# A change to a kernel

A Trainium2 kernel in raw Bass. Each change is traced through the code before it is run; then its result is given, and at the end why.

## The inputs

The reference program's inputs, by name, type and shape:

~~~text
L0_attn_hidden_states: float32 [4, 2048, 256]
L0_attn_Wq: float32 [256, 256]
L0_attn_bq: float32 [256]
L0_attn_Wk: float32 [256, 256]
L0_attn_bk: float32 [256]
L0_attn_Wv: float32 [256, 256]
L0_attn_bv: float32 [256]
L0_attn_Wproj: float32 [16, 256]
L0_attn_log_bandwidth: float32 [16]
L0_ffn_gate_w: float32 [256, 64]
L0_ffn_shared_gate_w: float32 [256, 1]
L0_ffn_shared_gate_up_w: float32 [256, 1024]
L0_ffn_shared_down_w: float32 [512, 256]
L0_ffn_expert_gate_up_w: float32 [64, 256, 256]
L0_ffn_expert_down_w: float32 [64, 128, 256]
~~~

## The kernel

This version passes the check below. Parts that the changes do not touch are left out, as marked.

~~~python
import itertools
import concourse.bass as bass
from concourse import mybir
from contextlib import ExitStack
fp32 = mybir.dt.float32
u32 = mybir.dt.uint32
i32 = mybir.dt.int32
ALU = mybir.AluOpType
ACT = mybir.ActivationFunctionType
AX = mybir.AxisListType
NB, NT, C, H, D = 4, 2048, 256, 16, 16
KB = NT // 128
NE, CAP, TOPK = 64, 128, 8
NI, NS = 128, 512
TOK = NB * NT
NTILE = TOK // 128
NZB = 6
NTB = 8
VW = KB * C + 16
SLOTS = 256
WEIGHTS = {"fst": 10, "fn": 7, "xT": 7, "v": 7, "z": 8, "zT": 3, "cst": 10, "cn": 7, "xst": 10, "hn": 7, "hT": 7, "lg": 4,
           "rm": 15, "re": 8, "sc": 14, "sm": 9, "gu": 7, "dn": 8}
# ... lines 23 to 39 left out
def view(a, offset, dims):
    return bass.AP(a.tensor, a.offset + offset, [list(a.ap[0])] + [list(d) for d in dims])
def rows_at(blk):
    return 8 + 12 * blk
def rest_at(blk):
    return 60 + 48 * blk
def front_at(f, blk):
    return 2 + 86 * (f - 1) + 10 * blk
def z_at(f, tt):
    return front_at(f, 3) + 20 + 2 * tt
def timetable(b):
    pe, dv, ac, sy = [], [], [], []
# ... lines 52 to 91 left out
        sy += [(204 + 4 * kb, "vl", b + 1, kb) for kb in range(KB)]
    for n in range(NZB, NB * H):
        if (n - NZB) // H == b:
            s = 64 * ((n - NZB) % H // 4) + 61 + (n - NZB) % 4
            sy += [(s, "zb", n)]
    if b == 0:
        sy += [(12 + 14 * i, "zero", i) for i in range(NTILE // 4)]
    key = lambda e: e[0]
    return sorted(pe, key=key), sorted(dv, key=key), sorted(ac, key=key), sorted(sy, key=key)
def bank_uses():
    use, fills = {}, [0] * 8
    def take(unit, k):
        use[unit] = (k, fills[k])
        fills[k] += 1
    ring = 0
    for unit in front0_order():
        take(unit, ring % 7)
        ring += 1
    for q in range(16):
        for nn in range(4):
            take(("q", q, nn), nn)
        for t in range(4):
            take(("qt", q, t), 7)
    ring = 0
    for b in range(NB):
        for e in timetable(b)[0]:
            if e[1] == "z" and e[3] or e[1] == "lg" and e[4]:
                continue
            take({"z": e[1:3], "lg": e[1:4]}.get(e[1], e[1:]), 4 + ring % 3)
            ring += 1
    for unit in tail_order():
        take(unit, 4 + ring % 3)
        ring += 1
    take(("pv",), 7)
    for g in range(8):
        for i in range(2):
            take(("pk", g, i), 7)
    for n in range(NE):
        take(("et", n), n % 2)
        take(("eg", n), 2)
        take(("ed", n), 3)
    return use, fills
def fused_units():
    return [("M", p, hh, cc, tq) for tq in range(4) for p in range(2) for hh in range(2) for cc in range(2)]
def front0_order():
    m = fused_units()
    x = [[("xT", 0, k, 0), ("xT", 0, k, 1)] for k in range(4)]
    o = m[0:12] + x[0] + m[12:16] + x[1] + m[16:22] + x[2] + m[22:28] + x[3] + m[28:32]
    return o + [("bias",), ("z", 0), ("v", 0, 0, 0), ("v", 0, 0, 1), ("zT", 0)] + [("v", 0, k, i) for k in range(1, 4) for i in range(2)]
def gate_units(b, k):
    return [("gu", b, k, m, up) for m in range(4) for up in range(2)]
def tail_first():
    b = NB - 1
    o = [("hT", b, 0, 0), ("hT", b, 0, 1), ("hT", b, 1, 0), ("hT", b, 1, 1), ("lg", b, 0)]
    o += [("hT", b, 2, 0), ("hT", b, 2, 1), ("lg", b, 1), ("hT", b, 3, 0), ("hT", b, 3, 1), ("lg", b, 2), ("lg", b, 3)]
    g = gate_units(b, 0)
    o += g[0:4] + [("mT", b, 0)] + g[4:6] + [("mT", b, 1)] + g[6:8] + [("mT", b, 2)]
    return o + [("mT", b, 3), ("dn", b, 0, 0), ("dn", b, 0, 1)]
def tail_shared():
    b = NB - 1
    o = []
    for k in range(1, 4):
        o += gate_units(b, k) + [("dn", b, k, 0), ("dn", b, k, 1)]
    return o
def shared_in_step(n):
    o = tail_shared()
    return o[2 * (n + 1):2 * (n + 1) + 2]
def slots_in_step(n):
    if n % 8 == 3 and n // 8 + 2 < 8:
        return n // 8 + 2
    return None
def tail_order():
    o = tail_first() + [("fs", 0, 0), ("fs", 0, 1), ("fs", 1, 0), ("fs", 1, 1)]
    for n in range(-1, NE + 1):
        g = slots_in_step(n)
        if g is not None:
            o += [("fs", g, 0), ("fs", g, 1)]
        o += shared_in_step(n)
    return o
class Pace:
    def __init__(self, entries):
        self.entries, self.at = entries, 0
    def due(self, slot):
        o = []
        while self.at < len(self.entries) and self.entries[self.at][0] <= slot:
            o.append(self.entries[self.at][1:])
            self.at += 1
        return o
class Count:
    def __init__(self):
        self.n = 0
    def up(self, k=1):
        self.n += k
        return self.n
def build(nc, x, Wq, bq, Wk, bk, WvT, bv, WpT, lbw, gates_w, sgu_w, sdn_w, egu_w, edn_w, out):
    with ExitStack() as ctx:
        pe, act, dve, pool, sp = nc.tensor, nc.scalar, nc.vector, nc.gpsimd, nc.sync
        def sb(name, shape, dt=fp32):
            return ctx.enter_context(nc.sbuf_tensor(name, shape, dt))
        def dram(name, shape):
            return nc.dram_tensor(name, shape, fp32, kind="Internal").ap()
        def sem(name):
            return ctx.enter_context(nc.semaphore(name))
        ZQ = dram("zq_rows", (NB, H, H, 128))
        VD = dram("v_rows", (TOK, C))
        MD = dram("fused_w", (16, 128, 1024))
        XH = dram("h_rows", (TOK + 128, C + NE))
        X1 = dram("x1_rows", (TOK, C))
        Y = [dram(f"y_rows{i}", (TOK + 128, C)) for i in range(2)]
        CUM = dram("cum_rows", (NE, NTILE, 128))
        TB = sb("TB", [128, NTB * NT])
        ZB = sb("ZB", [128, NZB * NT])
        V = sb("V", [128, VW])
        ctxn = sb("ctxn", [128, KB, C])
        scr = sb("scr", [128, 4608])
        XF = sb("XF", [128, 2, NT])
# ... lines 208 to 227 left out
        rs = [sb(f"rs{i}", [128, 4]) for i in range(5)]
        zero = sb("zero", [128, 256])
# ... lines 230 to 233 left out
        ps = [ctx.enter_context(nc.psum_tensor(f"ps{i}", [128, 512], fp32)) for i in range(8)]
        full = [sem(f"full{k}") for k in range(8)]
        empty = [sem(f"empty{k}") for k in range(8)]
        use, _ = bank_uses()
# ... lines 238 to 251 left out
        s_xmv, s_xrs, s_h = sem("s_xmv"), sem("s_xrs"), sem("s_h")
        s_omv, s_ors = sem("s_omv"), sem("s_ors")
# ... lines 254 to 256 left out
        q_x1 = [sem(f"q_x1{i}") for i in range(4)]
        q_h = [sem(f"q_h{i}") for i in range(4)]
        q_zq, q_y, q_zy = sem("q_zq"), sem("q_y"), sem("q_zy")
# ... lines 260 to 266 left out
        Yv = [y_[0:TOK, :].rearrange("(n i p) c -> n p i c", p=128, i=4) for y_ in Y]
        outv = out.rearrange("b (k i p) c -> (b k) p i c", p=128, i=4)
        T0, S0 = TB[:, 0:1], scr[:, 0:1]
        X0 = XF[:, 0, 0:1]
# ... lines 271 to 276 left out
        BD = view(Z0, 0, [[128, 16], [1, 128]])
        BDsum = view(Z0, 2048, [[1, 128]])
        wqk = [view(Z0, 4096 + 512 * p, [[C, 2], [1, C]]) for p in range(2)]
        def fused_of(tt):
            return view(T0, 1024 * tt, [[512, 2], [1, 512]])
        def fused_piece(unit):
            _, p, hh, cc, tq = unit
            return view(T0, 4096 * tq + 512 * cc + 256 * p + 128 * hh, [[1024, 4], [1, 128]])
        def mbuf(t):
            return view(S0, 1024 * (t % 3), [[512, 2], [1, 512]])
        def x_in(b, k):
            if b == 0:
                return view(ctxn[:, 0, 0:1], 1024 * k, [[512, 2], [256, 2], [1, 256]])
            return view(X0, 512 * k, [[NT, 2], [256, 2], [1, 256]])
        def xT_of(b, k):
            return XF[:, :, 512 * k:512 * k + 512]
        def logits(b, k):
            return view(S0, 260 * k if b == last else 3392, [[NE + 1, 4], [1, NE + 1]])
        def rows4(a):
            return [a[:, i, :] for i in range(4)]
        def x_rows(b, k):
            return [x_in(b, k)[:, i // 2, i % 2, :] for i in range(4)]
        last = NB - 1
        def x_of(b, k):
            return view(T0, 1024 * k, [[256, 4], [1, 256]]) if b == last else view(S0, 1024 * (k % 2), [[256, 4], [1, 256]])
        def x1_of(b, k):
            return x_of(b, k) if b == last else view(S0, 0, [[256, 4], [1, 256]])
        def h_of(b, k):
            return view(T0, 4096 + 1024 * k, [[256, 4], [1, 256]]) if b == last else view(S0, 1024, [[256, 4], [1, 256]])
        def hT_of(b, k):
            return XF[:, :, 512 * k:512 * k + 512] if b == last else view(X0, 1024 * (k % 2), [[512, 2], [1, 512]])
        def before_hT(b, k):
            if b == last:
                return "dn", b - 1, 3, 1
            if k > 1:
                return "gu", b, k - 2, 3, 1
            return ("gu", b - 1, k + 2, 3, 1) if b else ("z", last)
        def act_of(b):
            return view(T0, 0, [[512, 4], [1, 512]]) if b == last else view(X0, 2048, [[512, 4], [1, 512]])
        def y_of(b):
            return view(T0, 2048, [[256, 4], [1, 256]]) if b == last else view(S0, 1024, [[256, 4], [1, 256]])
        def routing(b, k):
            base, o = (T0, 8192 + 1344 * k) if b == last else (S0, 2048)
            b64 = (TB if b == last else scr)[0:NE, 0:1]
            return (view(base, o, [[64, 4], [1, 64]]), view(base, o + 256, [[64, 4], [1, 64]]),
                    view(base, o + 512, [[65, 4], [1, 65]]), view(base, o + 772, [[8, 4], [1, 8]]),
                    view(base, o + 804, [[1, 4]]), view(base, o + 808, [[1, 4]]), view(b64, o + 812, [[1, 512]]))
        def distances(n):
            if n in own:
                return s_dist, sum(i in own for i in range(n + 1))
            return s_abs, sum(i not in own for i in range(n + 1))
        def row_used(o):
            tiles = [256 * (o // H) + 64 * (o % H // 4) + 4 * kb + o % 4 for kb in range(KB)]
            ends = [[n for n in tiles if (n in own) == e][-1:] for e in (False, True)]
            return [distances(n[0]) for n in ends if n]
        def piece_done(t):
            f, tt = t // 16 + 1, t % 16
            if tt == 15:
                k, m = use["z", f]
                return full[k], m + 1
            return s_zm, 15 * (f - 1) + tt + 1
        def tile_used(n):
            if n % 64 == 63:
                k, m = use["q", n // 64, 3]
                return full[k], m + 1
            return s_used, n + 1 - n // 64
        def tile(e):
            return TB[:, (e % NTB) * NT:(e % NTB + 1) * NT]
        def zrow(n):
            return ZB[:, (n % NZB) * NT:(n % NZB + 1) * NT]
        CS = view(ctxn[:, 0, 0:1], 0, [[128, 32], [1, 128]])
# ... lines 348 to 357 left out
        GC = view(E0, 3008, [[128, 4], [1, 128]])
        t2_ = view(E0, 3520, [[128, 4], [1, 128]])
        order = [32 * (g % 2) + 8 * (g // 2) + i for g in range(8) for i in range(8)]
        NX = 6
        AHEAD = NX - 2
        wplace = [view(S0, 1040 + 768 * i, [[1, 768]]) for i in range(4)] + [view(T0, 14720 + 768 * i, [[1, 768]]) for i in range(2)]
        wplace += [view(T0, 3072 + 768 * i, [[1, 768]]) for i in range(6)] + [view(T0, 8192 + 768 * i, [[1, 768]]) for i in range(6)]
        NW = len(wplace)
        q_ew = [sem(f"q_ew{i}") for i in range(NW)]
        q_xe = [sem(f"q_xe{i}") for i in range(NX)]
        q_sc = [sem(f"q_sc{i}") for i in range(2)]
        s_iota, s_shift, s_pick, s_hit, s_idx = (sem(n) for n in ("s_iota", "s_shift", "s_pick", "s_hit", "s_idx"))
        s_es, s_end = sem("s_es"), sem("s_end")
        q_cs, q_px = sem("q_cs"), sem("q_px")
        W1 = TB[:, 0:1]
        WX = 8192
# ... lines 374 to 379 left out
        x1s = [rows4(view(ZB[:, 0:1], 1024 * i, [[256, 4], [1, 256]])) for i in range(8)]
        x1s += [[a[:, :] for a in nzk]]
        x1s += [rows4(view(wsgu[:, 0, 0:1], 1024 * i, [[256, 4], [1, 256]])) for i in range(2)]
        x1s += [rows4(view(wsdn[:, 0, 0:1], 0, [[256, 4], [1, 256]]))]
        x1s += [rows4(view(E0, 1024 * i, [[256, 4], [1, 256]])) for i in range(4)]
        def chain_of(n):
            return n % 2 if n >= 14 else 1
        def added_before(n):
            return sum(chain_of(i) == chain_of(n) for i in range(n))
        NF = 5
        NG = NTILE // 4
        NX1 = 12
        q_f = [sem(f"q_f{i}") for i in range(NG)]
        q_o = sem("q_o")
        s_fs, s_nm, s_fa, s_fo = sem("s_fs"), sem("s_nm"), sem("s_fa"), sem("s_fo")
        yt = [[view(a_, o + 1024 * c, [[256, 4], [1, 256]]) for c in range(2)]
              for a_, o in [(T0, 2048 * i) for i in range(8)] + [(a_, 2048 * i) for a_ in (S0, V[:, 0:1], ctxn[:, 0, 0:1], X0)
                                                                 for i in range(2)]]
        nm = [view(bw[:, 0, 0:1], 4 * i, [[1, 4]]) for i in range(NG)]
        def fetched(n):
            return 48 if n >= NX1 else 32
        def sync_program():
            for k in range(4):
# ... lines 403 to 412 left out
            sp.wait_ge(s_zero, 1)
            sp.dma_start(XH[TOK:TOK + 128, 0:C], zero[:, 0:C]).then_inc(q_zero, 16)
            sp.dma_start(XH[TOK:TOK + 128, C:C + NE], zero[:, 0:NE]).then_inc(q_zero, 16)
            sp.dma_start(Y[0][TOK:TOK + 128, :], zero[:, 0:C]).then_inc(q_zero, 16)
            for tq in range(4):
                for unit in fused_units()[8 * tq:8 * tq + 8]:
                    k, m = use[unit]
                    sp.wait_ge(empty[k], m + 1)
                sp.dma_start(MD[4 * tq:4 * tq + 4].rearrange("t p c -> p t c"),
                             view(T0, 4096 * tq, [[1024, 4], [1, 1024]])).then_inc(q_ms[tq], 16)
            sync_stage("zq", 0)
            for n in range(NZB):
# ... lines 425 to 430 left out
        def sync_stage(what, b, k=0, i=0):
# ... lines 432 to 435 left out
                    for w in row_used(o):
                        sp.wait_ge(*w)
                sp.wait_ge(q_zq, 32 * (src_b + 1))
                src = bass.AP(ZQ.tensor, ZQ[src_b].offset + g * NT, [[0, 128], [1, NT]])
                sp.dma_start(zrow(n), src).then_inc(q_zb[n % NZB], 16)
            elif what == "zero":
                sp.dma_start(Yv[1][b], view(zero[:, 0:1], 0, [[0, 4], [1, 256]])).then_inc(q_zy, 16)
            elif what == "x":
                kk, m = use["v", 0, 3, 1] if b == 1 else use["z", b - 1]
                sp.wait_ge(full[kk], m + 1)
                for i in range(2):
                    sp.dma_start(x_in(b, k)[:, i], xT_v[b, k][:, 2 * i:2 * i + 2, :]).then_inc(q_x[k], 16)
            elif what == "zq":
# ... lines 449 to 468 left out
            elif what == "a":
                if b == last:
                    sp.wait_ge(*tile_used(1023))
                elif k > 1:
                    sp.wait_ge(q_x1[k - 2], 16 * (b + 1))
                elif b == 0:
                    kk, m = use["z", last]
                    sp.wait_ge(full[kk], m + 1)
                elif k:
                    sp.wait_ge(q_y, 64 * b)
                else:
                    sp.wait_ge(s_h, 4 * b)
                sp.dma_start(x_of(b, k), xT_v[b, k]).then_inc(q_a[k], 16)
            elif what == "xl":
                sp.wait_ge(q_x1[k], 16 * (b + 1))
                if k:
                    sp.wait_ge(s_h, 4 * b + k)
                else:
                    sp.wait_ge(q_x1[2], 16 * (b + 1))
                sp.dma_start(x1_of(b, k), X1v[4 * b + k]).then_inc(q_xl, 16)
            elif what == "x1":
                sp.wait_ge(s_xs, 4 * b + k + 1)
                sp.dma_start(X1v[4 * b + k], x_of(b, k)).then_inc(q_x1[k], 16)
            elif what == "h":
                sp.wait_ge(s_h, 4 * b + k + 1)
                sp.dma_start(XHv[4 * b + k][:, :, 0:C], h_of(b, k)).then_inc(q_h[k], 16)
            elif what == "cum":
                kk, m = use["mT", b, k]
# ... lines 497 to 499 left out
            elif what == "w2":
                sp.wait_ge(s_wn, 4 * b + k + 1)
                sp.dma_start(XHv[4 * b + k][:, :, C:C + NE], routing(b, k)[0]).then_inc(q_w2[k], 16)
            elif what == "y":
                kk, m = use["dn", b, k, 1]
                sp.wait_ge(empty[kk], m + 1)
                sp.dma_start(Yv[0][4 * b + k], y_of(b)).then_inc(q_y, 16)
        def sync_expert(n):
            s = n % NW
            if n >= NW:
                k, m = use["ed", n - NW]
                sp.wait_ge(full[k], m + 1)
            sp.dma_start(wgu[s], egu_w[order[n]].rearrange("(k p) f -> p k f", p=128)).then_inc(q_ew[s], 16)
            sp.dma_start(wdn[s], edn_w[order[n]]).then_inc(q_ew[s], 16)
        def sync_x1(n, done):
            if n == 8:
                for i in range(4):
                    sp.dma_start(x1s[n][i], X1v[n][:, i, :]).then_inc(done, 16)
            else:
                r = x1s[n][0]
                sp.dma_start(view(r, 0, [[256, 4], [1, 256]]), X1v[n]).then_inc(done, 16)
        def sync_cum(h, i, j):
            sp.dma_start(CS[64 * h + i:64 * h + j],
                         CUM[32 * h:32 * h + 32, i:j].rearrange("e i t -> i e t")).then_inc(q_cs, 16)
        def sync_tail():
            b = last
            for k in range(4):
                sync_stage("a", b, k)
            sp.wait_ge(q_y, 192)
            for k in range(4):
                sp.wait_ge(q_h[k], 48)
                sp.wait_ge(q_w2[k], 48)
                sp.wait_ge(q_cum[k], 48)
# ... lines 533 to 544 left out
            for k in range(4):
                sp.wait_ge(q_x1[k], 64)
                sp.wait_ge(q_h[k], 64)
                for c in range(2):
                    kk, mm = use["hT", b, k, c]
                    sp.wait_ge(full[kk], mm + 1)
            for n in range(6, 12):
                sync_expert(n)
            for k in range(5):
                if k < 4:
                    sync_stage("cum", b, k)
                if k:
                    sp.wait_ge(q_cum[k - 1], 64)
                    for h in range(2):
                        sync_cum(h, 44 + 4 * k, 48 + 4 * k)
            for k in range(4):
                sync_stage("w2", b, k)
            sync_stage("y", b, 0)
            for k in range(4):
                sp.wait_ge(q_w2[k], 64)
            for n in range(12, NW):
                sync_expert(n)
            done = 1
            for n in range(-1, NE + 1):
                if n >= 2 and n + NW - 2 < NE:
                    sync_expert(n + NW - 2)
                if done < 4 and ("dn", b, done, 1) in shared_in_step(n - 2):
                    sync_stage("y", b, done)
                    done += 1
                    if done == 4:
                        for i in range(9, NX1):
                            sync_x1(i, q_px)
            sp.wait_ge(q_y, 256)
            sp.wait_ge(q_zy, 256)
            for c in range(2):
                sp.wait_ge(q_sc[c], 16 * sum(chain_of(i) == c for i in range(NE)))
            for n in range(NG):
                for c in range(2):
                    sp.dma_start(yt[n][c], Yv[c][n]).then_inc(q_f[n], 16)
                if n >= NX1:
                    sync_x1(n, q_f[n])
            for n in range(NG):
                sp.wait_ge(s_fo, n + 1)
                sp.dma_start(outv[n], yt[n][0]).then_inc(q_o, 16)
            sp.wait_ge(q_o, 16 * NG)
            sp.wait_ge(q_zero, 48)
        def flip(unit, src4, c):
            k, m = use[unit]
            for i in range(4):
                ins = pe.transpose(ps[k][:, 128 * i:128 * i + 128], src4[i][:, 128 * c:128 * c + 128], ident[:, :])
            ins.then_inc(full[k], 1)
        def tensor_stage(what, b, k=0, i=0, up=0):
            unit = {"gu": (what, b, k, i, up), "zT": (what, b), "lg": (what, b, k), "mT": (what, b, k),
# ... lines 598 to 643 left out
            elif what == "hT":
                pe.wait_ge(s_h, 4 * b + k + 1)
                flip(unit, rows4(h_of(b, k)), i)
            elif what == "lg":
# ... lines 648 to 680 left out
        def tensor_quad_out(q, t):
            kk, mm = use["q", q, t]
            k, m = use["qt", q, t]
            pe.wait_ge(empty[kk], mm + 1)
            if m:
                pe.wait_ge(empty[k], m)
            for i in range(4):
                ins = pe.transpose(ps[k][:, 128 * i:128 * i + 128], cT[t % 2][:, 128 * i:128 * i + 128], ident[:, :])
            ins.then_inc(full[k], 1)
        def tensor_fused(unit):
            k, m = use[unit]
            _, p, hh, cc, tq = unit
            if m:
                pe.wait_ge(empty[k], m)
            pe.wait_ge(q_w, 224)
            pe.matmul(ps[k][:, :], wqk[p][:, hh, 128 * cc:128 * cc + 128], BD[:, 4 * tq:4 * tq + 4, :],
                      start=True, stop=True).then_inc(full[k], 1)
        def tensor_bias():
            k, m = use["bias",]
            pe.wait_ge(empty[k], m)
            pe.wait_ge(s_bds, 1)
            for hh in range(2):
                pe.matmul(ps[k][:, hh:hh + 1], BDsum, bqc[:, hh:hh + 1], start=True, stop=True)
                ins = pe.matmul(ps[k][:, 128 + 128 * hh:256 + 128 * hh], view(bkc[:, hh:hh + 1], 0, [[0, 128]]), BDsum,
                                start=True, stop=True)
            ins.then_inc(full[k], 1)
# ... lines 707 to 776 left out
        def tensor_tail():
# ... lines 778 to 788 left out
            for n in range(-1, NE + 1):
# ... lines 790 to 802 left out
                if 0 <= n < NE:
# ... lines 804 to 806 left out
                    pe.wait_ge(empty[kk], mm + 1)
                    pe.wait_ge(q_ew[n % NW], 32 * (n // NW + 1))
                    for f in range(2):
                        for c in range(2):
# ... lines 811 to 813 left out
                if n > 0:
# ... lines 815 to 818 left out
                    pe.wait_ge(empty[kk], mm + 1)
                    pe.matmul(ps[k][:, 0:256], ae[e % 2], wdn[e % NW], start=True, stop=True).then_inc(full[k], 1)
        def scalar_stage(what, b, k=0, m=0):
            if what in ("xT", "hT"):
# ... lines 823 to 833 left out
            elif what == "gu":
# ... lines 835 to 838 left out
                    act.wait_ge(full[kk], mm + 1)
                elif m == 0 and b != last:
                    kk, mm = use[("dn", b - 1, 3, 1) if b else ("z", last)]
                    act.wait_ge(full[kk], mm + 1)
                elif m == 0:
                    for i in range(2):
                        act.wait_ge(q_x1[i], 64)
                    act.wait_ge(s_h, 14)
                act.activation(act_of(b)[:, m, :], ps[bank][:, :], ACT.Silu).then_inc(empty[bank], 1)
        def scalar_program():
            act.dma_start(wqk[0], Wq.rearrange("(k p) n -> p k n", p=128)).then_inc(q_w, 16)
            act.dma_start(wqk[1], Wk.rearrange("(k p) n -> p k n", p=128)).then_inc(q_w, 16)
            act.dma_start(bb[:, 0:H], bass.AP(lbw.tensor, lbw.offset, [[0, 128], [1, H]])).then_inc(q_w, 16)
            act.dma_start(bb[:, H:H + 1], bass.AP(lbw.tensor, lbw.offset, [[0, 8], [1, H], [1, 1]])).then_inc(q_w, 16)
            act.dma_start(bqc[:, :], bq).then_inc(q_w, 16)
            act.dma_start(bkc[:, :], bk).then_inc(q_w, 16)
            act.wait_ge(s_bd, 1)
            for h in (0, 2, 4, 6):
                act.dma_start(BD[16 * h:16 * h + 16, :, 16 * h:16 * h + 16], WpT).then_inc(q_w, 16)
            act.wait_ge(q_w, 224)
            act.activation(bt[:, 0, :], bb, ACT.Abs).then_inc(s_a, 1)
            act.wait_ge(s_a, 1)
            act.activation(bt[:, 1, :], bt[:, 0, :], ACT.Exp, scale=-1.0).then_inc(s_a, 1)
            act.wait_ge(s_a, 2)
            act.activation(bt[:, 2, :], bt[:, 1, :], ACT.Ln, bias=1.0).then_inc(s_sp, 1)
            for unit in front0_order():
                if unit[0] == "xT" and unit[3]:
                    scalar_stage("xT", 0, unit[2])
                elif unit[0] == "M" and unit[3] == 0:
                    k, m = use[unit]
                    act.wait_ge(full[k], m + 1)
                    act.activation(fused_piece(unit), view(ps[k][:, 0:1], 0, [[128, 4], [1, 128]]), ACT.Copy).then_inc(empty[k], 1)
            for b in range(NB):
                pace = Pace(timetable(b)[2])
                act.wait_ge(s_nz, b + 1)
                for n in range(SLOTS):
                    head = 16 * b + 4 * (n // 64) + n % 4
                    kb, g = n // 4 % 16, head % H
                    for e in pace.due(n - 1):
                        scalar_stage(*e)
                    if 256 * b + n in own:
                        continue
                    if kb == 0:
                        act.wait_ge(q_zb[head % NZB], 16 * (head // NZB + 1))
                    e = 256 * b + n
                    if e >= NTB:
                        act.wait_ge(*tile_used(e - NTB))
                    else:
                        act.wait_ge(q_ms[e // 2], 16)
                    act.activation(tile(e), zrow(head), ACT.Abs, bias=nzk[b][:, kb * H + g:kb * H + g + 1],
                                   scale=1.0).then_inc(s_abs, 1)
                for e in pace.due(SLOTS + 64):
                    scalar_stage(*e)
            scalar_tail()
        def scalar_tail():
# ... lines 894 to 919 left out
                        act.wait_ge(q_sc[chain_of(e - NX)], 16 * (added_before(e - NX) + 1))
                    act.activation(ye[e % NX], ps[k][:, 0:256], ACT.Copy,
                                   scale=xe[e % NX][:, C + order[e]:C + order[e] + 1]).then_inc(empty[k], 1)
            for n in range(NG):
                act.wait_ge(s_nm, n + 1)
                for i in range(4):
                    ins = act.activation(yt[n][0][:, i, :], yt[n][0][:, i, :], ACT.Identity,
                                         bias=nm[n][:, i:i + 1], scale=1.0)
                ins.then_inc(s_fa, 1)
        def vector_stats(s, src4, done, v, half=None):
            rows = (0, 1, 2, 3) if half is None else (2 * half, 2 * half + 1)
            for i in rows:
                ins = dve.bn_stats(st6[s][:, i, :], src4[i])
            ins.then_inc(s_v, 1)
            dve.wait_ge(s_v, v.up())
            for i in rows:
                ins = dve.bn_aggr(mv[s][:, i, :], st6[s][:, i, :])
            if half != 0:
                ins.then_inc(done, 1)
        def vector_norm(s, dst4, src4, done, half):
            for i in (2 * half, 2 * half + 1):
                ins = dve.tensor_scalar(dst4[i], src4[i], mv[s][:, i, 0:1], rs[s][:, i:i + 1],
                                        ALU.subtract, ALU.mult)
            if half:
                ins.then_inc(done, 1)
        def vector_both(v, what, b, k):
            vector_stage(v, what, b, k, 0)
            vector_stage(v, what, b, k, 1)
        def vector_stage(v, what, b, k=0, i=0):
# ... lines 949 to 960 left out
            elif what == "v":
# ... lines 962 to 968 left out
                dve.tensor_tensor(vst if b else view(V[:, o:o + 1], 0, [[256, 2], [1, 256]]),
                                  view(ps[bank][:, 0:1], 0, [[256, 2], [1, 256]]),
                                  view(bvb, 0, [[0, 2], [1, 256]]), ALU.add).then_inc(empty[bank], 1)
            elif what == "z":
                bank, u = use["z", b]
# ... lines 974 to 979 left out
                dve.wait_ge(empty[bank], u + 1)
                dve.tensor_tensor(nzk[b][:, :], nzk[b][:, :], kbias, ALU.add).then_inc(s_nz, 1)
            elif what == "zT":
                bank, u = use["zT", b]
# ... lines 984 to 1008 left out
            elif what == "hn":
                dve.wait_ge(s_xrs, 4 * b + k + 1)
                if b != last:
                    if k:
                        dve.wait_ge(q_y, 16 * (4 * b + k))
                    else:
                        dve.wait_ge(q_x1[3], 16 * (b + 1))
                vector_norm(k, rows4(h_of(b, k)), rows4(x1_of(b, k)), s_h, i)
            elif what == "hT":
# ... lines 1018 to 1022 left out
            elif what == "lg":
                bank, u = use["lg", b, k]
                dve.wait_ge(full[bank], u + 1)
                if b == k == 0:
                    dve.wait_ge(q_zq, 32 * NB)
                    for j in range(2):
                        dve.wait_ge(q_vs[j], 16 * 4 * last)
                dve.tensor_copy(logits(b, k),
                                view(ps[bank][:, 0:1], 0, [[65, 4], [1, 65]])).then_inc(empty[bank], 1)
# ... lines 1032 to 1054 left out
            elif what == "sc":
# ... lines 1056 to 1059 left out
                dve.tensor_tensor_scan(cm, ps[bank][0:NE, :], view(zero[0:NE, 0:1], 0, [[0, 512]]), carry[:, :],
                                       ALU.add, ALU.add).then_inc(empty[bank], 1)
                dve.wait_ge(empty[bank], u + 1)
                dve.tensor_copy(carry[:, :], cm[:, 511:512]).then_inc(s_v, 1)
                v.up()
            elif what == "sm":
                R4, M4, E4, mx, sm, sg4, cm = routing(b, k)
                dve.wait_ge(s_w0, 4 * b + k + 1)
                dve.wait_ge(s_ex, 4 * b + k + 1)
                dve.tensor_reduce(sm, R4, AX.X, ALU.add).then_inc(s_v, 1)
                dve.wait_ge(s_v, v.up())
                dve.reciprocal(sm, sm).then_inc(s_sm, 1)
                dve.tensor_scalar(sg4, E4[:, :, 64], 1.0, None, ALU.add).then_inc(s_v, 1)
                dve.wait_ge(s_v, v.up())
                dve.reciprocal(sg[:, 4 * k:4 * k + 4], sg4).then_inc(s_v, 1)
# ... lines 1075 to 1082 left out
            elif what == "dn":
                bank, u = use["dn", b, k, i]
                dve.wait_ge(full[bank], u + 1)
                dve.wait_ge(s_v, v.n)
                if b != last:
                    dve.wait_ge(q_h[k], 16 * (b + 1))
                elif k:
                    dve.wait_ge(q_y, 16 * (4 * b + k))
                else:
                    for j in range(2, 4):
                        dve.wait_ge(q_x1[j], 64)
                    dve.wait_ge(s_h, 16)
                for t in range(2):
                    ti = 2 * i + t
                    ins = dve.tensor_scalar(y_of(b)[:, ti, :], ps[bank][:, 256 * t:256 * t + 256],
                                            sg[:, 4 * k + ti:4 * k + ti + 1], None, ALU.mult)
                ins.then_inc(empty[bank], 1)
        def vector_quad_copy(q, t):
            bank, u = use["q", q, t]
            dve.wait_ge(full[bank], u + 1)
            if q or t > 1:
                k, m = use["qt", q if t > 1 else q - 1, (t - 2) % 4]
                dve.wait_ge(full[k], m + 1)
            dve.tensor_copy(cT[t % 2][:, :], ps[bank][:, :]).then_inc(empty[bank], 1)
        def vector_quad_scale(q, t):
            bank, u = use["qt", q, t]
            b = q // 4
            dve.wait_ge(full[bank], u + 1)
            if b:
                dve.wait_ge(s_xs, 4 * b)
            dve.tensor_copy(view(ctxn[:, 0, 0:1], 4 * t * C + 64 * (q % 4), [[C, 4], [16, 4], [1, 16]]),
                            view(ps[bank][:, 0:1], 0, [[128, 4], [32, 4], [1, 16]])).then_inc(empty[bank], 1)
        def vector_quad_out(q, step):
            if step < 4:
                vector_quad_copy(q, step)
            if step >= 2:
                vector_quad_scale(q, step - 2)
        def vector_program():
# ... lines 1121 to 1123 left out
            dve.memset(V[:, KB * C:VW], 0.0).then_inc(s_pad, 1)
            dve.memset(zero[:, :], 0.0).then_inc(s_zero, 1)
            vector_both(v, "fst", 0, 0)
            vector_both(v, "fst", 0, 1)
# ... lines 1128 to 1130 left out
            dve.wait_ge(q_w, 224)
            dve.tensor_reduce(BDsum, view(Z0, 0, [[1, 128], [128, 16]]), AX.X, ALU.add).then_inc(s_bds, 1)
            dve.wait_ge(s_sp, 1)
            dve.tensor_scalar(bt[:, 0, :], bb, 0.0, None, ALU.max).then_inc(s_b, 1)
            dve.wait_ge(s_b, 1)
            dve.tensor_tensor(bt[:, 1, :], bt[:, 0, :], bt[:, 2, :], ALU.add).then_inc(s_b, 1)
            dve.wait_ge(s_b, 2)
            dve.tensor_scalar(bb, bt[:, 1, :], 1e-4, None, ALU.add).then_inc(s_b, 1)
            dve.wait_ge(s_b, 3)
            dve.reciprocal(ib[:, :], bb).then_inc(s_b, 1)
# ... lines 1141 to 1167 left out
            for b in range(NB):
                pace = Pace(timetable(b)[1])
                vector_columns(b)
                for n in range(SLOTS):
# ... lines 1172 to 1178 left out
                    T = tile(256 * b + n)
# ... lines 1180 to 1191 left out
        def vector_columns(b):
            dve.wait_ge(s_nz, b + 1)
            if b:
                dve.wait_ge(s_bump, 256 * b)
            dve.tensor_scalar(kz[:, 0, :], nzk[b][:, :], -2.0, None, ALU.mult)
            dve.tensor_scalar(kz[:, 1, :], nzk[b][:, :], -1.0, 1.0, ALU.mult, ALU.add).then_inc(s_kz, 1)
        def vector_distances(b, n):
            head = 16 * b + 4 * (n // 64) + n % 4
            kb, g = n // 4 % 16, head % H
            e = 256 * b + n
            dve.wait_ge(s_kz, b + 1)
            dve.wait_ge(q_zb[head % NZB], 16 * (head // NZB + 1))
            if e >= NTB:
                dve.wait_ge(*tile_used(e - NTB))
            else:
                dve.wait_ge(q_ms[e // 2], 16)
            dve.scalar_tensor_tensor(tile(e), zrow(head), kz[:, 0, kb * H + g:kb * H + g + 1], zrow(head), ALU.subtract, ALU.max,
                                     reverse0=True).then_inc(s_dist, 1)
        def vector_hits(c, v):
            for i in range(2):
                sl = slice(8 * c + 4 * i, 8 * c + 4 * i + 4)
                s4 = view(iof, 0, [[0, 4], [1, 128]])
                end = view(CS[:, sl, 127:128], 0, [[128, 4], [0, 128]])
                dve.tensor_tensor(hit[:, sl, :], s4, view(prev_c, 8 * c + 4 * i, [[1, 4], [0, 128]]), ALU.is_ge)
                dve.wait_ge(s_hit, 2 * c + i)
                dve.tensor_tensor(t2_, s4, end, ALU.is_lt).then_inc(s_v, 1)
                dve.wait_ge(s_v, v.up())
                dve.tensor_tensor(hit[:, sl, :], hit[:, sl, :], t2_, ALU.mult).then_inc(s_hit, 1)
        def vector_slots(g, v):
            h, c = g % 2, g // 2
            for i in range(2):
# ... lines 1223 to 1229 left out
                dve.wait_ge(s_v, v.up())
                dve.tensor_tensor(ta[:, sl], view(ps[7][:, 0:1], 2 * e0, [[2, 4]]), tf[:, sl], ALU.add).then_inc(empty[7], 1)
                dve.wait_ge(full[k], m + 1)
                dve.tensor_scalar(GC, view(ps[k][:, 0:1], 0, [[128, 4], [1, 128]]), scol[:, 0:1], None,
                                  ALU.is_le).then_inc(empty[k], 1)
                dve.wait_ge(empty[k], m + 1)
                dve.tensor_reduce(off[:, sl], GC, AX.X, ALU.add).then_inc(s_v, 1)
                dve.wait_ge(s_v, v.up())
                dve.tensor_tensor(tf[:, sl], off[:, sl], ta[:, sl], ALU.add).then_inc(s_v, 1)
                dve.wait_ge(s_v, v.up())
                dve.tensor_copy(idx2[:, sl], tf[:, sl]).then_inc(s_idx, 1)
        def vector_tail(v):
# ... lines 1242 to 1272 left out
            dve.tensor_scalar(nsc, scol[:, 0:1], -1.0, None, ALU.mult)
            dve.tensor_scalar(sc8, scol[:, 0:1], 8064.0, None, ALU.add).then_inc(s_pick, 1)
            k, m = use["pv",]
            dve.wait_ge(full[k], m + 1)
# ... lines 1277 to 1308 left out
            for n in range(NG):
                if n + 1 < NG:
                    vector_sum(n + 1, v)
                s = n % NF
                dve.wait_ge(s_fa, n + 1)
                if n == 0:
                    dve.wait_ge(q_px, 16 * (NX1 + 3))
                for i in range(4):
                    ins = dve.scalar_tensor_tensor(yt[n][0][:, i, :], yt[n][0][:, i, :], rs[s][:, i:i + 1], x1s[n][i],
                                                   ALU.mult, ALU.add)
                ins.then_inc(s_fo, 1)
        def vector_sum(n, v):
            s = n % NF
            dve.wait_ge(q_f[n], fetched(n))
            dve.tensor_tensor(yt[n][0], yt[n][0], yt[n][1], ALU.add).then_inc(s_fs, 1)
            dve.wait_ge(s_fs, n + 1)
            vector_stats(s, rows4(yt[n][0]), s_omv, v)
        def pool_rstd(s, moments, n, done, p, eps=1e-5):
            pool.wait_ge(moments, n)
            pool.tensor_scalar(ve[s][:, :], view(mv[s][:, 0, 1:2], 0, [[2, 4]]), eps, None, ALU.add).then_inc(s_p, 1)
            pool.wait_ge(s_p, p.up())
            pool.tensor_tensor(rs[s][:, :], ve[s][:, :], mhalf[:, 0:4], ALU.pow).then_inc(done, 1)
        def pool_route(b, k):
            R4, M4, E4, mx, sm, sg4, cm = routing(b, k)
            pool.wait_ge(s_ex, 4 * b + k + 1)
            pool.tensor_tensor(R4, E4[:, :, 0:64], M4, ALU.mult).then_inc(s_w0, 1)
            pool.wait_ge(s_sm, 4 * b + k + 1)
            pool.tensor_tensor(R4, R4, view(sm, 0, [[1, 4], [0, 64]]), ALU.mult).then_inc(s_wn, 1)
        def pool_program():
# ... lines 1338 to 1381 left out
            for k in range(4):
                pool.wait_ge(q_h[k], 64)
                pool.wait_ge(q_w2[k], 64)
                pool.wait_ge(q_cum[k], 64)
# ... lines 1386 to 1402 left out
        def pool_gather(n):
            s = n % NX
            pool.wait_ge(s_idx, 2 * (n // 8) + 2)
            if n >= NX:
                k, m = use["ed", n - NX]
                pool.wait_ge(empty[k], m + 1)
            pool.indirect_dma_start(xe[s], None, XH, bass.IndirectOffsetOnAxis(
                ap=idx2[:, order[n]:order[n] + 1].bitcast(u32), axis=0)).then_inc(q_xe[s], 16)
        def pool_add(n):
            c = chain_of(n)
            k, m = use["ed", n]
            pool.wait_ge(empty[k], m + 1)
            if c == 0 and added_before(n) == 0:
                pool.wait_ge(q_y, 256)
            elif c and added_before(n) == 0:
                pool.wait_ge(q_zy, 256)
            else:
                pool.wait_ge(q_sc[c], 16 * added_before(n))
            pool.indirect_dma_start(Y[c], bass.IndirectOffsetOnAxis(
                ap=idx2[:, order[n]:order[n] + 1].bitcast(u32), axis=0), ye[n % NX], None,
                compute_op=ALU.add).then_inc(q_sc[c], 16)
        sync_program()
        tensor_program()
# ... lines 1426 to 1428 left out
_A = 'L0_attn_'
_F = 'L0_ffn_'
def kernel(**inputs):
# ... lines 1432 to 1449 left out
    for n, a in lay.items():
        a = _np.ascontiguousarray(a)
        arrays["in_" + n] = a
        args.append(nc.dram_tensor("in_" + n, a.shape, _mybir.dt.from_np(a.dtype), kind="ExternalInput").ap())
    out = nc.dram_tensor("out_0", (4, 2048, 256), _mybir.dt.float32, kind="ExternalOutput").ap()
# ... lines 1455 to 1458 left out
~~~

## The check

Each version is built for the chip and then run in the instruction-level simulator with its race detector on. The run must end, and the outputs must be finite and agree with the reference within bounds. A version can fail by a data race, a semaphore race, a deadlock, NaN or inf, wrong values, a read of memory that it has not written, or a refusal by the build. The simulator fills memory that was never written with NaN and refuses most reads of bytes that still belong to an earlier tile.

## Change 1, to the kernel above

~~~diff
--- before.py
+++ after.py
@@ -95,7 +95,7 @@
             s = 64 * ((n - NZB) % H // 4) + 61 + (n - NZB) % 4
             sy += [(s, "zb", n)]
     if b == 0:
-        sy += [(12 + 14 * i, "zero", i) for i in range(NTILE // 4)]
+        sy += [(12 + 12 * i, "zero", i) for i in range(NTILE // 4 + 4)]
     key = lambda e: e[0]
     return sorted(pe, key=key), sorted(dv, key=key), sorted(ac, key=key), sorted(sy, key=key)
 def bank_uses():
@@ -155,7 +155,7 @@
     return o
 def shared_in_step(n):
     o = tail_shared()
-    return o[2 * (n + 1):2 * (n + 1) + 2]
+    return o[n // 2:n // 2 + 1] if n >= 0 and n % 2 == 0 else []
 def slots_in_step(n):
     if n % 8 == 3 and n // 8 + 2 < 8:
         return n // 8 + 2
@@ -312,9 +312,9 @@
                 return "gu", b, k - 2, 3, 1
             return ("gu", b - 1, k + 2, 3, 1) if b else ("z", last)
         def act_of(b):
-            return view(T0, 0, [[512, 4], [1, 512]]) if b == last else view(X0, 2048, [[512, 4], [1, 512]])
-        def y_of(b):
-            return view(T0, 2048, [[256, 4], [1, 256]]) if b == last else view(S0, 1024, [[256, 4], [1, 256]])
+            return view(T0, 4096, [[512, 4], [1, 512]]) if b == last else view(X0, 2048, [[512, 4], [1, 512]])
+        def y_of(b, k):
+            return view(T0, 1024 * k, [[256, 4], [1, 256]]) if b == last else view(S0, 1024, [[256, 4], [1, 256]])
         def routing(b, k):
             base, o = (T0, 8192 + 1344 * k) if b == last else (S0, 2048)
             b64 = (TB if b == last else scr)[0:NE, 0:1]
@@ -361,7 +361,7 @@
         NX = 6
         AHEAD = NX - 2
         wplace = [view(S0, 1040 + 768 * i, [[1, 768]]) for i in range(4)] + [view(T0, 14720 + 768 * i, [[1, 768]]) for i in range(2)]
-        wplace += [view(T0, 3072 + 768 * i, [[1, 768]]) for i in range(6)] + [view(T0, 8192 + 768 * i, [[1, 768]]) for i in range(6)]
+        wplace += [view(T0, 6144 + 768 * i, [[1, 768]]) for i in range(2)] + [view(T0, 8192 + 768 * i, [[1, 768]]) for i in range(6)]
         NW = len(wplace)
         q_ew = [sem(f"q_ew{i}") for i in range(NW)]
         q_xe = [sem(f"q_xe{i}") for i in range(NX)]
@@ -383,17 +383,19 @@
         x1s += [rows4(view(wsdn[:, 0, 0:1], 0, [[256, 4], [1, 256]]))]
         x1s += [rows4(view(E0, 1024 * i, [[256, 4], [1, 256]])) for i in range(4)]
         def chain_of(n):
-            return n % 2 if n >= 14 else 1
+            return n % 2
         def added_before(n):
             return sum(chain_of(i) == chain_of(n) for i in range(n))
         NF = 5
         NG = NTILE // 4
-        NX1 = 12
+        NX1 = 9
+        NY = 14
+        AHEAD_Y = 9
         q_f = [sem(f"q_f{i}") for i in range(NG)]
         q_o = sem("q_o")
         s_fs, s_nm, s_fa, s_fo = sem("s_fs"), sem("s_nm"), sem("s_fa"), sem("s_fo")
         yt = [[view(a_, o + 1024 * c, [[256, 4], [1, 256]]) for c in range(2)]
-              for a_, o in [(T0, 2048 * i) for i in range(8)] + [(a_, 2048 * i) for a_ in (S0, V[:, 0:1], ctxn[:, 0, 0:1], X0)
+              for a_, o in [(T0, 2048 * i) for i in range(2, 8)] + [(a_, 2048 * i) for a_ in (S0, V[:, 0:1], ctxn[:, 0, 0:1], X0)
                                                                  for i in range(2)]]
         nm = [view(bw[:, 0, 0:1], 4 * i, [[1, 4]]) for i in range(NG)]
         def fetched(n):
@@ -439,7 +441,8 @@
                 src = bass.AP(ZQ.tensor, ZQ[src_b].offset + g * NT, [[0, 128], [1, NT]])
                 sp.dma_start(zrow(n), src).then_inc(q_zb[n % NZB], 16)
             elif what == "zero":
-                sp.dma_start(Yv[1][b], view(zero[:, 0:1], 0, [[0, 4], [1, 256]])).then_inc(q_zy, 16)
+                rows = Yv[1][b] if b < NTILE // 4 else Yv[0][b - 4]
+                sp.dma_start(rows, view(zero[:, 0:1], 0, [[0, 4], [1, 256]])).then_inc(q_zy, 16)
             elif what == "x":
                 kk, m = use["v", 0, 3, 1] if b == 1 else use["z", b - 1]
                 sp.wait_ge(full[kk], m + 1)
@@ -503,7 +506,7 @@
             elif what == "y":
                 kk, m = use["dn", b, k, 1]
                 sp.wait_ge(empty[kk], m + 1)
-                sp.dma_start(Yv[0][4 * b + k], y_of(b)).then_inc(q_y, 16)
+                sp.dma_start(Yv[0][4 * b + k], y_of(b, k)).then_inc(q_y, 16)
         def sync_expert(n):
             s = n % NW
             if n >= NW:
@@ -548,7 +551,7 @@
                 for c in range(2):
                     kk, mm = use["hT", b, k, c]
                     sp.wait_ge(full[kk], mm + 1)
-            for n in range(6, 12):
+            for n in range(6, 8):
                 sync_expert(n)
             for k in range(5):
                 if k < 4:
@@ -559,35 +562,32 @@
                         sync_cum(h, 44 + 4 * k, 48 + 4 * k)
             for k in range(4):
                 sync_stage("w2", b, k)
-            sync_stage("y", b, 0)
             for k in range(4):
                 sp.wait_ge(q_w2[k], 64)
-            for n in range(12, NW):
+            for n in range(8, NW):
                 sync_expert(n)
-            done = 1
-            for n in range(-1, NE + 1):
-                if n >= 2 and n + NW - 2 < NE:
-                    sync_expert(n + NW - 2)
-                if done < 4 and ("dn", b, done, 1) in shared_in_step(n - 2):
-                    sync_stage("y", b, done)
-                    done += 1
-                    if done == 4:
-                        for i in range(9, NX1):
-                            sync_x1(i, q_px)
-            sp.wait_ge(q_y, 256)
-            sp.wait_ge(q_zy, 256)
+            for n in range(2, NE - NW + 2):
+                sync_expert(n + NW - 2)
             for c in range(2):
                 sp.wait_ge(q_sc[c], 16 * sum(chain_of(i) == c for i in range(NE)))
-            for n in range(NG):
-                for c in range(2):
-                    sp.dma_start(yt[n][c], Yv[c][n]).then_inc(q_f[n], 16)
-                if n >= NX1:
-                    sync_x1(n, q_f[n])
+            k, m = use["dn", b, 3, 1]
+            sp.wait_ge(full[k], m + 1)
+            for n in range(AHEAD_Y):
+                sync_load(n)
             for n in range(NG):
                 sp.wait_ge(s_fo, n + 1)
-                sp.dma_start(outv[n], yt[n][0]).then_inc(q_o, 16)
+                sp.dma_start(outv[n], yt[n % NY][0]).then_inc(q_o, 16)
+                if n + AHEAD_Y < NG:
+                    sync_load(n + AHEAD_Y)
             sp.wait_ge(q_o, 16 * NG)
             sp.wait_ge(q_zero, 48)
+        def sync_load(n):
+            if n == NY:
+                sp.wait_ge(q_o, 32)
+            for c in range(2):
+                sp.dma_start(yt[n % NY][c], Yv[c][n]).then_inc(q_f[n], 16)
+            if n >= NX1:
+                sync_x1(n, q_f[n])
         def flip(unit, src4, c):
             k, m = use[unit]
             for i in range(4):
@@ -842,8 +842,10 @@
                     act.wait_ge(full[kk], mm + 1)
                 elif m == 0:
                     for i in range(2):
-                        act.wait_ge(q_x1[i], 64)
-                    act.wait_ge(s_h, 14)
+                        act.wait_ge(q_h[i], 64)
+                        for c in range(2):
+                            kk, mm = use["hT", b, i, c]
+                            act.wait_ge(full[kk], mm + 1)
                 act.activation(act_of(b)[:, m, :], ps[bank][:, :], ACT.Silu).then_inc(empty[bank], 1)
         def scalar_program():
             act.dma_start(wqk[0], Wq.rearrange("(k p) n -> p k n", p=128)).then_inc(q_w, 16)
@@ -923,7 +925,7 @@
             for n in range(NG):
                 act.wait_ge(s_nm, n + 1)
                 for i in range(4):
-                    ins = act.activation(yt[n][0][:, i, :], yt[n][0][:, i, :], ACT.Identity,
+                    ins = act.activation(yt[n % NY][0][:, i, :], yt[n % NY][0][:, i, :], ACT.Identity,
                                          bias=nm[n][:, i:i + 1], scale=1.0)
                 ins.then_inc(s_fa, 1)
         def vector_stats(s, src4, done, v, half=None):
@@ -1086,15 +1088,12 @@
                 dve.wait_ge(s_v, v.n)
                 if b != last:
                     dve.wait_ge(q_h[k], 16 * (b + 1))
-                elif k:
-                    dve.wait_ge(q_y, 16 * (4 * b + k))
                 else:
-                    for j in range(2, 4):
-                        dve.wait_ge(q_x1[j], 64)
+                    dve.wait_ge(q_x1[k], 64)
                     dve.wait_ge(s_h, 16)
                 for t in range(2):
                     ti = 2 * i + t
-                    ins = dve.tensor_scalar(y_of(b)[:, ti, :], ps[bank][:, 256 * t:256 * t + 256],
+                    ins = dve.tensor_scalar(y_of(b, k)[:, ti, :], ps[bank][:, 256 * t:256 * t + 256],
                                             sg[:, 4 * k + ti:4 * k + ti + 1], None, ALU.mult)
                 ins.then_inc(empty[bank], 1)
         def vector_quad_copy(q, t):
@@ -1314,15 +1313,19 @@
                 if n == 0:
                     dve.wait_ge(q_px, 16 * (NX1 + 3))
                 for i in range(4):
-                    ins = dve.scalar_tensor_tensor(yt[n][0][:, i, :], yt[n][0][:, i, :], rs[s][:, i:i + 1], x1s[n][i],
+                    ins = dve.scalar_tensor_tensor(yt[n % NY][0][:, i, :], yt[n % NY][0][:, i, :], rs[s][:, i:i + 1], x1s[n][i],
                                                    ALU.mult, ALU.add)
                 ins.then_inc(s_fo, 1)
         def vector_sum(n, v):
             s = n % NF
             dve.wait_ge(q_f[n], fetched(n))
-            dve.tensor_tensor(yt[n][0], yt[n][0], yt[n][1], ALU.add).then_inc(s_fs, 1)
-            dve.wait_ge(s_fs, n + 1)
-            vector_stats(s, rows4(yt[n][0]), s_omv, v)
+            t = yt[n % NY][0]
+            dve.tensor_tensor(t, t, yt[n % NY][1], ALU.add).then_inc(s_fs, 1)
+            dve.wait_ge(s_fs, n + 1 + max(0, n - 12))
+            if n >= 12:
+                dve.tensor_tensor(t, t, y_of(last, n - 12), ALU.add).then_inc(s_fs, 1)
+                dve.wait_ge(s_fs, 2 * n - 10)
+            vector_stats(s, rows4(yt[n % NY][0]), s_omv, v)
         def pool_rstd(s, moments, n, done, p, eps=1e-5):
             pool.wait_ge(moments, n)
             pool.tensor_scalar(ve[s][:, :], view(mv[s][:, 0, 1:2], 0, [[2, 4]]), eps, None, ALU.add).then_inc(s_p, 1)
@@ -1413,9 +1416,10 @@
             k, m = use["ed", n]
             pool.wait_ge(empty[k], m + 1)
             if c == 0 and added_before(n) == 0:
-                pool.wait_ge(q_y, 256)
+                pool.wait_ge(q_y, 192)
+                pool.wait_ge(q_zy, 320)
             elif c and added_before(n) == 0:
-                pool.wait_ge(q_zy, 256)
+                pool.wait_ge(q_zy, 320)
             else:
                 pool.wait_ge(q_sc[c], 16 * added_before(n))
             pool.indirect_dma_start(Y[c], bass.IndirectOffsetOnAxis(
~~~

### Trace

1. The hunks in order.
   - `timetable`: 20 "zero" entries at `12 + 12*i`, on `q_zy`.
   - `shared_in_step`: one shared unit per even step.
   - `act_of(last)` moves to T0 4096. `y_of(last, k)` becomes four tiles at T0 1024*k.
   - `wplace` loses four places in T0.
   - `chain_of` is `n % 2`. `NX1` 9, `NY` 14, `AHEAD_Y` 9, and `yt` starts at T0 4096.
   - The "zero" stage also writes `Yv[0][12..15]`.
   - `sync_tail` drops the last block's "y" stores, reorders the expert loads and stores `out` from a ring, with `sync_load` added.
   - `scalar_stage` "gu" and `vector_stage` "dn" get new waits.
   - `scalar_tail`, `vector_program` and `vector_sum` index `n % NY`; `vector_sum` adds `y_of` for n >= 12.
   - `pool_add` waits on `q_y` 192 and `q_zy` 320.

2. Zeroing. NTILE is 64, so i runs 0..19, and the last slot is 12 + 228 = 240, below 256. Entries 0..15 write `Yv[1][i]`; 16..19 write `Yv[0][12..15]`, the rows the last block no longer stores. Twenty DMAs give 320, which both chains require in full. The printed "y" stores of blocks 0..2 give 12 * 16 = 192, matching `q_y, 192`. No printed wait still asks for 256 on `q_y`.

3. Shared units. `tail_shared()` has 3 * 10 = 30 units. Step 0 takes unit 0, step 30 takes unit 15, step 58 takes unit 29, and step 60 gives an empty slice. Slot steps have n % 8 == 3, which is odd, so they never share a step with a unit. `bank_uses` derives its counts from the same function. The consumers in `tensor_tail`, `scalar_tail` and `vector_tail` are left out and are not guessed at.

4. T0 in the tail: y 0..4095, act 4096..6143, places 6 and 7 at 6144..7679, places 8..13 at 8192..12799, places 4 and 5 at 14720..16255.
   - Is act writing over h tiles still being read? It covers h tiles 0 and 1; `act.wait_ge(q_h[i], 64)` and the `full` wait on both hT flips close both reads.
   - Does y overwrite x1? `q_x1[k], 64` covers the store and `s_h, 16` the normalisation reads.
   - Places 6 and 7 lie over h tiles 2 and 3. The sync waits on `q_h[k]` and hT precede them.

5. Removing `sync_stage("y", b, 0)` also removes its wait on `empty` of dn. Could experts 8..13 land over routing data in use? `q_w2[3] >= 64` implies `s_wn` and hence `s_sm` for k = 3. That k's sigmoid work follows `s_sm`, but its routing base is 12224, so `E4[:, 0, 64]` is 12224 + 512 + 64 = 12800 and `sg4` is 13032. Expert 13 ends at 12799, so there is no overlap. For k = 2, `sg4` is 11688, inside expert 12. Its reciprocal increments `s_v` before the k = 3 instructions; the count `v.up()` for that increment falls in lines left out, though k = 3's `dve.wait_ge(s_v, v.up())` is the visible guard. No fault is shown.

6. Expert order: NW is 4 + 2 + 2 + 6 = 14. The loop `range(2, 52)` calls experts 14..63, and each waits for `full` of `ed` n - 14. The chains then have 32 adds each, and the sum over `chain_of` agrees.

7. `x1s`: tiles 0..7 give one DMA each and tile 8 gives four, so 12 increments, equal to NX1 + 3. Tiles 9..15 arrive through `sync_load`, three DMAs per `q_f[n]`, matching 48. Tiles 9..11 overwrite shared weights after `full` of dn (3, 1), which follows the last gu and dn reads. The lines that load tiles 0..8 are left out.

8. `vector_sum` counts. At n = 11 the wait is 12 after 12 increments. At n = 12: 13, then 2*12 - 10 = 14. At n = 15: 15 + 1 + 3 = 19, then 20. Each wait equals every increment issued so far. `yt` starts at 4096, so `y_of` at 0..4095 is not overwritten by the ring.

9. The ring itself. Slots are six in T0 and eight in scr, V, ctxn and XF, so 14. Loads 0..8 go first; then loop n stores slot n and loads n + 9. Load 9 is called at n = 0, load 13 at n = 4, load 14 at n = 5 and load 15 at n = 6. Load 14 overwrites slot 0 and load 15 slot 1. The guard is:
   `if n == NY: sp.wait_ge(q_o, 32)`.
   Does 32 mean stores 0 and 1 have finished?

10. At n = 5 the sync queue has passed `s_fo >= 6` and issued six stores, each `.then_inc(q_o, 16)`, before `sync_load(14)`. All six share `q_o`, so up to 96 increments can arrive while the wait asks for 32. Nothing earlier in the loop waits on `q_o`; the waits on `s_fo` order the vector results, not completion of a store. The Trainium skill's page on DMA says that completion is not FIFO per issuing engine, and that with DMAs in flight on one semaphore, another's early engine completions can fill the count. Portions of all six can therefore meet 32 while store 0 is still reading `yt[0][0]`.

11. Does another dependency order store 0 before load 14? Loads 9..13 touch other slots and `q_f` semaphores. The vector work for rows 1..5 waits on `q_f`, `s_fs`, `s_v` and `s_fa`, none of which follows a store. `sp.wait_ge(q_o, 16 * NG)` comes only at the end. The suspicion is not closed. The wait does not show that the store's read of slot 0 is over before the load's write, and likewise slot 1 for load 15.

12. Weighing. Zeroing, `s_fs`, `q_f`, `q_px`, places and the new waits close as far as printed. What remains is `q_o >= 32` with six stores outstanding: a wait that different increments can meet, present on every schedule because the sixth store is issued before the wait. Any data race on `yt[0][0]` would come later, at the load after the wait. The forecast is that the race detector reports a semaphore race on `q_o`, with a data race as second choice.

Verdict before the run: it fails with a semaphore race (chance of passing: 9 in 100).

### Result

The version failed with a semaphore race.

~~~text
SemaphoreRace: SP (I-1306) waits for semaphore $246 q_o >= 32, which can be met by SP (I-1279) (incremented it to 16), SP (I-1284) (incremented it to 32) and also by SP (I-1299) (incremented it to 80), SP (I-1304) (incremented it to 96): on hardware the wait may pass after either.
~~~

## Trying a fix

Step 10 found this: $246 `q_o` >= 32, asked by SP (I-1306), is open to all six stores; I-1279 and I-1284 reach 16 and 32, I-1299 and I-1304 reach 80 and 96. The wait before load 14 must ask for all six, 96, which covers slots 0 and 1.

~~~diff
--- before.py
+++ after.py
@@ -584,5 +584,5 @@
         def sync_load(n):
             if n == NY:
-                sp.wait_ge(q_o, 32)
+                sp.wait_ge(q_o, 16 * (NY - AHEAD_Y + 1))
             for c in range(2):
                 sp.dma_start(yt[n % NY][c], Yv[c][n]).then_inc(q_f[n], 16)
~~~

Load 14 is issued at n = 5 after stores 0 to 5, so 16 * 6 = 96 counts every increment issued. Later stores follow the wait on the same queue and cannot meet it early. Load 15 follows the same wait, so store 1 is finished too. No new semaphore or deadlock arises, since the six stores need nothing further. The remaining risk is a hidden fault in the last rows or in the values, such as the added `y_of` tiles. Chance of passing: 88 in 100.

The patched version passed the check.

The pass confirms that 96 in place of 32 clears the race; the patched version was not run on a chip. "The wait before load 14 must ask for all six" is too strong: the slots need only stores 0 and 1, whose own semaphore would do. The patch cures the fault but over-orders: load 14 also waits for stores 2 to 5. No hunk was tested alone.

## Why change 1 failed

The rule is in the message and in the Trainium skill's DMA page: completion is not FIFO per issuing engine, and DMAs in flight on one semaphore can fill each other's count. A count names particular stores only when every other increment on the semaphore is ordered after the wait or after the increments that the wait counts. Here stores 2 to 5 were ordered after neither.

A chip was not run: load 14 could overwrite `yt[0][0]` while store 0 still reads it only where the two use different engines for the same bytes. Within one ring a later write follows an earlier read, but nothing is ordered across the engines over which the packets may be spread.

The original kernel had 16 `yt` pairs and no slot reuse, and waited on `q_o` only for the full `16 * NG`.

The trace in hindsight. The forecast before the run was right. Step 10 decided it, and steps 9 and 11 hold with it: the sixth store is issued before the wait, and no other wait orders store 0 before load 14.

Step 1 is false where it says "`scalar_tail`, `vector_program` and `vector_sum` index `n % NY`": the middle loop belongs to `vector_tail`. The verdict does not depend on it.

Steps 3, 5 and 7 left parts to lines not printed. The patched version passes with those hunks unchanged, so the check found no fault there. The data race that step 12 gives as second choice was not what the run reported, and the patched version shows none.

To carry over. When a change turns one-use output buffers into a ring, count every store issued on the semaphore before the reuse wait; unless the stores left out of the count are ordered after the counted ones have finished, a wait for fewer than all of them does not say which stores have finished, so await the whole total issued by then, or give the stores being waited for a semaphore of their own and await its whole total.
